# Expert-token gather: one scratch copy of the normalised rows with a masked row index, and the release of the activation buffer to expert weights 6 and 7

A Trainium2 kernel in raw Bass, reviewed for correctness before it was run.

## The reference

~~~python
import numpy as np
import jax
import jax.numpy as jnp
def _softmax(x, axis=-1):
    return jax.nn.softmax(x, axis=axis)
def _gelu(x):
    return jax.nn.gelu(x, approximate=True)
def _silu(x):
    return jax.nn.silu(x)
def _sigmoid(x):
    return jax.nn.sigmoid(x)
def _layernorm(x, axis=-1, eps=1e-05):
    m = jnp.mean(x, axis=axis, keepdims=True)
    v = jnp.var(x, axis=axis, keepdims=True)
    return (x - m) / jnp.sqrt(v + eps)
def _scatter_add(tgt, idx, src, axis=0):
    return tgt.at[idx].add(src)
def _segment_sum(src, seg, n):
    return jax.ops.segment_sum(src, seg, n)
kernel_name = 'mk_perceiver_d1_seqx_r2_bcdeb9'
def setup_inputs(seed: int=0):
    np.random.seed(seed)
    _w = jnp.asarray
    def _rec_inputs():
        import jax
        import jax.numpy as jnp
        _rk = jax.random.key(seed)
        x = 7.22e-05 + 1 * jax.random.normal(jax.random.fold_in(_rk, 1), (16, 64, 512), jnp.float32)
        _lenS = 64 - jax.random.randint(jax.random.fold_in(_rk, 7), (16,), 0, max(1, 64 // 4) + 1, jnp.int32)
        _lenS2 = 1601 - jax.random.randint(jax.random.fold_in(_rk, 8), (16,), 0, max(1, 1601 // 4) + 1, jnp.int32)
        _ctx_1024P = jax.random.normal(jax.random.fold_in(_rk, 11), (16, 16, 512), jnp.float32)
        _ctx_1024c = jax.random.dirichlet(jax.random.fold_in(_rk, 511), 0.3 * jnp.ones((16,), jnp.float32), (16, 1601))
        _ctx_1024t = jnp.einsum('bsk,bkd->bsd', _ctx_1024c, _ctx_1024P)
        _ctx_1024t = _ctx_1024t * jax.lax.rsqrt(jnp.mean(jnp.square(_ctx_1024t)) + 1e-12) * 0.953939
        ctx_1024 = 4.13588e-05 + 0.999923 * (_ctx_1024t + 0.3 * jax.random.normal(jax.random.fold_in(_rk, 611), (16, 1601, 512), jnp.float32))
        _validS = jnp.arange(64)[None, :] < _lenS[:, None]
        _validS2 = jnp.arange(1601)[None, :] < _lenS2[:, None]
        _causal = jnp.tril(jnp.ones((64, 64), dtype=bool))
        mask_1x1xSxS2_ik0 = jnp.where(jnp.broadcast_to(_validS2[0:1, None, None, :], (1, 1, 64, 1601)), 0, 1).astype(jnp.int32)
        return (x, ctx_1024, mask_1x1xSxS2_ik0)
    x, ctx_1024, mask_1x1xSxS2_ik0 = _rec_inputs()
    def _L0_xattn_setup():
        import jax, jax.numpy as jnp
        import numpy as np
        D_MODEL = 512
        H = 16
        D_K = D_MODEL // H
        NEG = -1000000000.0
        key = jax.random.key(seed)
        ks = jax.random.split(key, 7)
        B, S = (4, 1024)
        q = jax.random.normal(ks[0], (B, S, D_MODEL), dtype=jnp.float32)
        k = jax.random.normal(ks[1], (B, S, D_MODEL), dtype=jnp.float32)
        v = jax.random.normal(ks[2], (B, S, D_MODEL), dtype=jnp.float32)
        mask = jnp.tril(jnp.ones((S, S), dtype=jnp.int32))[None, None, :, :]
        scale = 0.02
        w_q = jax.random.normal(ks[3], (D_MODEL, D_MODEL), dtype=jnp.float32) * scale
        w_k = jax.random.normal(ks[4], (D_MODEL, D_MODEL), dtype=jnp.float32) * scale
        w_v = jax.random.normal(ks[5], (D_MODEL, D_MODEL), dtype=jnp.float32) * scale
        w_o = jax.random.normal(ks[6], (D_MODEL, D_MODEL), dtype=jnp.float32) * scale
        return {'q': q, 'k': k, 'v': v, 'mask': mask, 'w_q': w_q, 'w_k': w_k, 'w_v': w_v, 'w_o': w_o}
    _L0_xattn_all = _L0_xattn_setup()
    _L0_xattn_in = {k: v for k, v in _L0_xattn_all.items() if k in ('w_q', 'w_k', 'w_v', 'w_o')}
    del _L0_xattn_all
    def _L0_attn_setup():
        import jax, jax.numpy as jnp
        import numpy as np
        B, N, C = (2, 1024, 512)
        H = 16
        HD = C // H
        R = 16
        LORA_SCALE = 32.0 / R
        ATTN_SCALE = HD ** (-0.5)
        key = jax.random.key(seed)
        ks = jax.random.split(key, 10)
        s = lambda fan_in: 1.0 / np.sqrt(fan_in)
        return {'x': jax.random.normal(ks[0], (B, N, C), dtype=jnp.float32), 'w_qkv': jax.random.normal(ks[1], (C, 3 * C), dtype=jnp.float32) * s(C), 'b_qkv': jax.random.normal(ks[2], (3 * C,), dtype=jnp.float32) * 0.02, 'a_q': jax.random.normal(ks[3], (HD, R), dtype=jnp.float32) * s(HD), 'b_q': jax.random.normal(ks[4], (R, HD), dtype=jnp.float32) * 0.02, 'a_v': jax.random.normal(ks[5], (HD, R), dtype=jnp.float32) * s(HD), 'b_v': jax.random.normal(ks[6], (R, HD), dtype=jnp.float32) * 0.02, 'w_proj': jax.random.normal(ks[7], (C, C), dtype=jnp.float32) * s(C), 'b_proj': jax.random.normal(ks[8], (C,), dtype=jnp.float32) * 0.02}
    _L0_attn_all = _L0_attn_setup()
    _L0_attn_in = {k: v for k, v in _L0_attn_all.items() if k in ('w_qkv', 'b_qkv', 'a_q', 'b_q', 'a_v', 'b_v', 'w_proj', 'b_proj')}
    del _L0_attn_all
    def _L0_ffn_setup():
        import jax, jax.numpy as jnp
        import numpy as np
        B, S, D, DO = (4, 1024, 512, 512)
        E, K = (20, 2)
        key = jax.random.key(seed)
        ks = jax.random.split(key, 6)
        sc_d = 1.0 / np.sqrt(D)
        sc_h = 1.0 / np.sqrt(D // 4)
        return {'x': jax.random.normal(ks[0], (B, S, D), jnp.float32), 'wg1': jax.random.normal(ks[1], (D, D // 4), jnp.float32) * sc_d, 'bg1': jnp.zeros((D // 4,), jnp.float32), 'wg2': jax.random.normal(ks[2], (D // 4, 2 * E), jnp.float32) * sc_h, 'bg2': jnp.zeros((2 * E,), jnp.float32), 'We': jax.random.normal(ks[3], (E, D, DO), jnp.float32) * sc_d, 'be': jnp.zeros((E, DO), jnp.float32)}
    _L0_ffn_all = _L0_ffn_setup()
    _L0_ffn_in = {k: v for k, v in _L0_ffn_all.items() if k in ('wg1', 'bg1', 'wg2', 'bg2', 'We', 'be')}
    del _L0_ffn_all
    return {'x': x, 'ctx_1024': ctx_1024, 'mask_1x1xSxS2_ik0': mask_1x1xSxS2_ik0, 'L0_xattn_w_q': _L0_xattn_in['w_q'], 'L0_xattn_w_k': _L0_xattn_in['w_k'], 'L0_xattn_w_v': _L0_xattn_in['w_v'], 'L0_xattn_w_o': _L0_xattn_in['w_o'], 'L0_attn_w_qkv': _L0_attn_in['w_qkv'], 'L0_attn_b_qkv': _L0_attn_in['b_qkv'], 'L0_attn_a_q': _L0_attn_in['a_q'], 'L0_attn_b_q': _L0_attn_in['b_q'], 'L0_attn_a_v': _L0_attn_in['a_v'], 'L0_attn_b_v': _L0_attn_in['b_v'], 'L0_attn_w_proj': _L0_attn_in['w_proj'], 'L0_attn_b_proj': _L0_attn_in['b_proj'], 'L0_ffn_wg1': _L0_ffn_in['wg1'], 'L0_ffn_bg1': _L0_ffn_in['bg1'], 'L0_ffn_wg2': _L0_ffn_in['wg2'], 'L0_ffn_bg2': _L0_ffn_in['bg2'], 'L0_ffn_We': _L0_ffn_in['We'], 'L0_ffn_be': _L0_ffn_in['be']}
def reference(x, ctx_1024, mask_1x1xSxS2_ik0, L0_xattn_w_q, L0_xattn_w_k, L0_xattn_w_v, L0_xattn_w_o, L0_attn_w_qkv, L0_attn_b_qkv, L0_attn_a_q, L0_attn_b_q, L0_attn_a_v, L0_attn_b_v, L0_attn_w_proj, L0_attn_b_proj, L0_ffn_wg1, L0_ffn_bg1, L0_ffn_wg2, L0_ffn_bg2, L0_ffn_We, L0_ffn_be):
    import jax
    import jax.numpy as jnp
    def _L0_xattn_ref(q, k, v, mask, w_q, w_k, w_v, w_o):
        import jax, jax.numpy as jnp
        import numpy as np
        D_MODEL = 512
        H = 16
        D_K = D_MODEL // H
        NEG = -1000000000.0
        B, S, _ = q.shape
        def proj(x, w):
            return (x @ w.T).reshape(B, -1, H, D_K).transpose(0, 2, 1, 3)
        query = proj(q, w_q)
        key_ = proj(k, w_k)
        value = proj(v, w_v)
        scores = jnp.einsum('bhqd,bhkd->bhqk', query, key_) / jnp.sqrt(jnp.asarray(D_K, dtype=query.dtype))
        scores = jnp.where(mask == 0, jnp.asarray(NEG, dtype=scores.dtype), scores)
        attn = jax.nn.softmax(scores, axis=-1)
        out = jnp.einsum('bhqk,bhkd->bhqd', attn, value)
        out = out.transpose(0, 2, 1, 3).reshape(B, -1, H * D_K)
        return out @ w_o.T
    def _L0_attn_ref(x, w_qkv, b_qkv, a_q, b_q, a_v, b_v, w_proj, b_proj):
        import jax, jax.numpy as jnp
        import numpy as np
        B, N, C = (2, 1024, 512)
        H = 16
        HD = C // H
        R = 16
        LORA_SCALE = 32.0 / R
        ATTN_SCALE = HD ** (-0.5)
        Bb, Nn, Cc = x.shape
        qkv = (x @ w_qkv + b_qkv).reshape(Bb, Nn, 3, H, HD).transpose(2, 0, 3, 1, 4)
        q, k, v = (qkv[0], qkv[1], qkv[2])
        q = q + jnp.einsum('bhnr,rd->bhnd', jnp.einsum('bhnd,dr->bhnr', q, a_q), b_q) * LORA_SCALE
        v = v + jnp.einsum('bhnr,rd->bhnd', jnp.einsum('bhnd,dr->bhnr', v, a_v), b_v) * LORA_SCALE
        attn = jax.nn.softmax(jnp.einsum('bhnd,bhmd->bhnm', q, k) * ATTN_SCALE, axis=-1)
        out = jnp.einsum('bhnm,bhmd->bhnd', attn, v)
        out = out.transpose(0, 2, 1, 3).reshape(Bb, Nn, Cc)
        return out @ w_proj + b_proj
    def _L0_ffn_ref(x, wg1, bg1, wg2, bg2, We, be):
        import jax, jax.numpy as jnp
        import numpy as np
        B, S, D, DO = (4, 1024, 512, 512)
        E, K = (20, 2)
        Bv, Sv, Dv = x.shape
        xf = x.reshape(-1, Dv)
        h = jax.nn.gelu(xf @ wg1 + bg1, approximate=False)
        logits = (xf @ 0.0 + (h @ wg2 + bg2))[:, :E] if False else (h @ wg2 + bg2)[:, :E]
        probs = jax.nn.softmax(logits, axis=-1)
        top_vals, top_idx = jax.lax.top_k(probs, K)
        N = xf.shape[0]
        gates = jnp.zeros((N, E), xf.dtype).at[jnp.arange(N)[:, None], top_idx].set(top_vals)
        def body(y, eb):
            We_e, be_e, g_e = eb
            return (y + g_e[:, None] * (xf @ We_e + be_e), None)
        y0 = jnp.zeros((N, be.shape[-1]), xf.dtype)
        y, _ = jax.lax.scan(body, y0, (We, be, gates.T))
        return y.reshape(Bv, Sv, -1)
    x = x + _L0_xattn_ref(_layernorm(x, axis=-1), ctx_1024, ctx_1024, mask_1x1xSxS2_ik0, L0_xattn_w_q, L0_xattn_w_k, L0_xattn_w_v, L0_xattn_w_o)
    x = x + _L0_attn_ref(_layernorm(x, axis=-1), L0_attn_w_qkv, L0_attn_b_qkv, L0_attn_a_q, L0_attn_b_q, L0_attn_a_v, L0_attn_b_v, L0_attn_w_proj, L0_attn_b_proj)
    x = x + _L0_ffn_ref(_layernorm(x, axis=-1), L0_ffn_wg1, L0_ffn_bg1, L0_ffn_wg2, L0_ffn_bg2, L0_ffn_We, L0_ffn_be)
    return x
_drawn_inputs = setup_inputs
def setup_inputs(seed=0):
    import zlib
    import numpy as np
    out = dict(_drawn_inputs(seed))
    spreads = {'L0_ffn_bg1': (0.0, 0.1), 'L0_ffn_bg2': (0.0, 0.1), 'L0_ffn_be': (0.0, 0.441)}
    factors = {'L0_xattn_w_q': 4.128, 'L0_xattn_w_k': 3.399}
    for name, (base, spread) in spreads.items():
        noise = np.random.default_rng([zlib.crc32(name.encode()), seed]).standard_normal(out[name].shape)
        drawn = base * np.exp(spread * noise) if base else spread * noise
        out[name] = jnp.asarray(drawn.astype(out[name].dtype))
    for name, factor in factors.items():
        out[name] = (out[name] * factor).astype(out[name].dtype)
    return out
~~~

## The kernel before

This version passed the check below.

Parts that the change does not touch are left out, as marked.

~~~python
import concourse.bass as bass
from concourse import mybir
from contextlib import ExitStack
class Tally:
    def __init__(self, sem):
        self.sem, self.n = sem, 0
    def on(self, ins):
        self.n += 1
        ins.then_inc(self.sem, 1)
        return ins
def perceiver(nc, t, out):
    f32, f32r, i32, u32 = mybir.dt.float32, mybir.dt.float32r, mybir.dt.int32, mybir.dt.uint32
    ALU, ACT, AX = mybir.AluOpType, mybir.ActivationFunctionType, mybir.AxisListType
    NB, D, T, CW, PW, NC_, E, X8 = 16, 512, 1024, 400, 112, 5, 20, 15
    EPS = 1e-5
    SCALE = 32.0 ** -0.5
    R, X, EARLY, SPLIT, BLOCKS = 8, 11, 5, 9, 35
    LAST, LEAD = E + X8, 96
    root = ExitStack()
    with root:
        def sem(name):
            return root.enter_context(nc.semaphore(name))
        def sb(name, shape, dt=f32, es=root):
            return es.enter_context(nc.sbuf_tensor(name, shape, dt))
        banks = root.enter_context(nc.psum_tensor("bank", [128, 8, 512], f32))
# ... lines 26 to 70 left out
        fl, cm, rows, fr, frow = zero[:, 0:16], zero[:, 16:16 + NC_], zero[:, 24:28], zero[0:NC_, 32:33], zero[0:1, 64:96]
        xn = raw[:, 1, 0:2, :]
        xt = [sb(f"xt{j}", [128, 4, 512], f32r, first) for j in range(2)]
        first.close()
# ... lines 75 to 85 left out
        bro = sb("bro", [128, D + 4 * 4 + 40])
        g1 = [sb(f"g1{j}", [128, 4, 128], f32r) for j in range(2)]
        gw = sb("gw", [128, 24])
        nbias = sb("nbias", [128, 8])
        bl = sb("bl", [128, 8])
        bproj, bcol, bg2 = bro[:, 0:D], bro[:, D:D + 16], bro[:, D + 16:D + 36]
        mid = ExitStack()
        kT = sb("kT", [128, 4, T], f32, mid)
        wh.append([sb(f"wh2{j}", [128, 4, D], f32r, mid) for j in range(2)])
        v2 = sb("v2", [128, 8, D], f32, mid)
        q2 = sb("q2", [128, 4, T], f32, mid)
        p2b = sb("p2b", [128, 8, 2, 64], f32, mid)
        pt2 = raw[:, 1].rearrange("p k n -> p (k n)").rearrange("p (s t q) -> p s t q", s=2, t=8)
        mx2 = sb("mx2", [128, 2, 16], f32, mid)
        ls2 = sb("ls2", [128, 3, 16], f32, mid)
        wh.append([sb(f"wh3{j}", [128, 4, D], f32r, mid) for j in range(2)])
        mid.close()
        xm = sb("xm", [128, 2, D])
        hx = xm[:, :, :].rearrange("p j n -> p (j n)")
        be = sb("be", [128, D])
        hT = sb("hT", [128, T])
        pr = sb("pr", [128, 8, E])
        gt = sb("gt", [128, 8, 32])
        mg = sb("mg", [128, 8, 8])
        mi = sb("mi", [128, 8, 8], u32)
        sg = sb("sg", [128, 8])
        gT = sb("gT", [128, 2, 128])
        gmg = sb("gmg", [128, 2, 8])
        warm = sb("warm", [128, 1])
        rb = sb("rb", [128, 16])
        tab = sb("tab", [128, BLOCKS])
        tok = sb("tok", [128, BLOCKS], u32)
        m12 = sb("m12", [128, 2, 8, E])
        selx = mbd[:, :, :].rearrange("p j n -> p (j n)")[:, 0:9 * E].rearrange("p (i e) -> p i e", e=E)
        sel = [selx[:, 0:4, :], selx[:, 5:9, :]]
        pre = sb("pre", [128, 9, E])
        sl2 = sb("sl2", [128, 8, E])
        at_pos, over, ahead = [hT[:, 320 * j:320 * j + 320].rearrange("p (c i e) -> p c i e", c=2, i=8) for j in range(3)]
        sf = sb("sf", [128, 2, 8])
        extra = sb("extra", [128, 2, 8])
        si = sb("si", [128, 2, 16], u32)
        sm = sb("sm", [E, 10])
        orep = sb("orep", [E, 128])
        ob = sb("ob", [1, 20])
        jc = sb("jc", [1, 15, E])
        jf = sb("jf", [1, 16])
        ji = sb("ji", [1, 16], i32)
        cs2 = sb("cs2", [128, 576])
        wr = sb("wr", [128, 4, 4, D])
        xi = sb("xi", [128, X, D])
        xall = acc[:, 0:8 * D].rearrange("p (i n) -> p i n", i=8)
        blk_in = hT[:, 0:16 * BLOCKS].rearrange("p (j b) -> p j b", j=16)
        p2 = [xall[:, 6:8, :].rearrange("p i n -> p (i n)").rearrange("p (t b k) -> p t b k", t=8, b=2), p2b[:, :, :, :]]
        g1raw = xall[:, 5, :].rearrange("p (k n) -> p k n", k=4)
        yo = [xm[:, 0, :], xm[:, 1, :], hT[:, 0:D], hT[:, D:T]]
        yga = wr[:, 0:4].rearrange("p r (a c) n -> p (r a) c n", c=2)
        xflat = [v[:, :, :].rearrange("p k n -> p (k n)") for v in xu]
        row_in = xflat[1][:, 2048:4096].rearrange("p (j r) -> p j r", j=16)
        put_in = [v.rearrange("p k n -> p (k n)")[:, 0:8 * 36].rearrange("p (j b) -> p j b", j=8) for v in g1]
        xo = [xflat[1][:, j * 1024:(j + 1) * 1024].rearrange("p (h k n) -> p h k n", h=2, k=4) for j in range(2)]
        wraws = [raw[:, r] for r in range(2)] + [wr[:, r] for r in range(4)]
        wraws += [acc[:, j * 2048:(j + 1) * 2048].rearrange("p (k n) -> p k n", k=4) for j in range(2)]
        wsplit = [[v[:, :, :] for v in wh[1]], [v[:, :, :] for v in wh[0]],
                  [xflat[0][:, j * 2048:(j + 1) * 2048].rearrange("p (k n) -> p k n", k=4) for j in range(2)]]
        upper, ones = cs2[:, 0:128], cs2[:, 128:256]
        tri, ks, beyond = cs2[0:E, 256:296], cs2[0:E, 300:307], cs2[0:E, 308:348]
        place1, iota, b128 = cs2[:, 360:376], cs2[:, 376:504], cs2[:, 504:504 + BLOCKS]
        no_place = cs2[:, 539:539 + BLOCKS]
        names = """d_cst d_k1 d_x0 d_x1 d_ctx d_cap d_xn d_raw0 d_raw1 d_par
            v_own p_ids v_ids g_rstd v_mv v_var v_xn p_xt a_xt v_xt a_w v_w p_q a_q g_own g_w
            a_ctx v_ctx p_k a_k v_k p_v a_v p_s v_max a_exp v_pt d_sh p_pv v_o v_cap v_cor a_cor v_rl g_pn v_dg p_dg  v_lora s_bar
            a_h v_h g_h p_o v_x1 s_redo v_r g_r g_ln a_nx p_n a_n v_n2 p_wl a_wl v_wl p_bl v_bl p_qd a_qd v_qd
            p_kT a_kT p_v2 a_v2 a_w2 v_w2 g_we g_xb p_sc v_sm a_e2 v_rl2 g_p2 p_t2 a_t2 p_a2 a_h2 v_h2 p_pj v_x2 p_n2 a_n2
            d_g1 d_gate a_g1 v_g1 p_g1 a_gelu p_lg g_rt a_le v_rt p_cnt v_row v_put p_tab v_tok v_ji
            g_gt p_gT a_gT p_be v_y g_xi a_we v_we a_wx v_wx p_xo a_xo v_xo p_y a_y v_out d_out
            """.split()
        S = {n: sem(n) for n in names}
        d_we = [sem(f"d_we{i}") for i in range(R)]
        d_xi = [sem(f"d_xi{i}") for i in range(X)]
        d_yo = [sem(f"d_yo{i}") for i in range(4)]
        d_ga = [sem(f"d_ga{i}") for i in range(8)]
        d_x = (S["d_x0"], S["d_x1"])
        d_raw = (S["d_raw0"], S["d_raw1"])
        BARRIER = 5
        REDONE = BARRIER + 48
# ... lines 171 to 218 left out
        def tensor(pe):
# ... lines 220 to 241 left out
            def turn_x(i):
                pe.wait_ge(S["d_cst"], 16)
                pe.wait_ge(S["v_xn"], i + 1)
                for ready in freed("x", i):
                    pe.wait_ge(*ready)
                turn4(pe, at("x", i), lambda k: xn[:, i % 2, k * 128:(k + 1) * 128]).then_inc(S["p_xt"], 1)
            def queries(m):
                pe.wait_ge(S["v_xt"], m // 4 * 4 + 4)
# ... lines 250 to 443 left out
            def finish():
# ... lines 445 to 468 left out
                def turn_norm(i):
# ... lines 470 to 472 left out
                    elif i == 1:
                        pe.wait_ge(S["v_wl"], 1)
                    turn4(pe, pb[3 + i % 2], lambda k: xall[:, i, k * 128:(k + 1) * 128]).then_inc(S["p_n"], 1)
                def queries2(hf, m):
                    pe.wait_ge(S["v_n2"], 4 * hf + 4)
# ... lines 478 to 557 left out
                def dense(what, i):
# ... lines 559 to 569 left out
                    elif what == "n2":
                        pe.wait_ge(S["a_nx"], 8 + i + 1)
                        pe.wait_ge(S["a_t2"], 2 * min(step_of["n2", i] - 1, 7) + i % 2 + 1)
                        if i >= 2:
                            pe.wait_ge(S["v_n2"], 8 + i - 1)
                        turn4(pe, pb[bank_of("n2", i)], lambda k: xall[:, i, k * 128:(k + 1) * 128]).then_inc(S["p_n2"], 1)
                    elif what == "ga":
                        pe.wait_ge(S["v_n2"], 14)
# ... lines 578 to 631 left out
                def turn_tokens(n):
                    if n >= LAST:
                        return
                    pe.wait_ge(d_xi[n % X], 16 * (n // X + 1))
                    if n >= 2:
                        pe.wait_ge(S["v_xo"], n - 1)
# ... lines 638 to 644 left out
                for j in range(16):
                    pe.wait_ge(S["v_put"], j // 8 + 1)
                    pe.wait_ge(S["v_row"], j // 4 + 2)
                    last = pe.matmul(pb[3][:, 0:36], row_in[:, j, :], put_in[j // 8][:, j % 8], start=(j == 0), stop=(j == 15))
                last.then_inc(S["p_tab"], 1)
                pe.wait_ge(S["v_rt"], 5)
                for a in range(2):
# ... lines 652 to 686 left out
                while guards:
                    guards.pop().__exit__(None, None, None)
                pe.wait_ge(S["a_gT"], 1)
                biases(range(8))
# ... lines 691 to 693 left out
            with pe.Else():
# ... lines 695 to 700 left out
                while guards:
                    guards.pop().__exit__(None, None, None)
                redo()
                finish()
# ... lines 705 to 712 left out
        STEPS = len(beside)
# ... lines 714 to 745 left out
        def scalar(act):
# ... lines 747 to 876 left out
            while guards:
                if len(guards) == 1:
                    redo()
                guards.pop().__exit__(None, None, None)
            act.drain().then_inc(S["s_bar"], 1)
            act.wait_ge(S["s_bar"], BARRIER)
# ... lines 883 to 911 left out
            weight_lora(0, 1)
            norm(0, 0, xall[:, 0, :])
            norm(1, 1, xall[:, 1, :])
            weight_lora(0, 2)
            weight_lora(0, 3)
            norm(2, 2, xall[:, 2, :])
            norm(3, 3, xall[:, 3, :])
            norm(4, 4, xall[:, 4, :])
            norm_hi(0)
            norm_hi(1)
            norm(5, 5, xall[:, 5, :])
            norm_hi(2)
            norm_hi(3)
            norm(6, 6, xall[:, 6, :])
            act.wait_ge(d_raw[0], 64)
            copy(wh[2][0][:, :, :], raw[:, 0]).then_inc(S["a_w2"], 1)
            norm(7, 7, xall[:, 7, :])
            queries2(0, 0)
            for i in range(4, 8):
# ... lines 931 to 970 left out
            def norms(step):
                for i in range(8):
                    if norm_at[i] == step:
                        norm(8 + i, i, xall[:, i, :])
            for step in range(STEPS):
                if step < 8:
# ... lines 977 to 1055 left out
            while guards:
                guards.pop().__exit__(None, None, None)
        def vector(dve):
            own = Tally(S["v_own"])
# ... lines 1060 to 1079 left out
            def variance(i, n):
                dve.wait_ge(own.sem, own.n)
                dve.tensor_scalar(rstd[:, i:i + n], mv[:, i:i + n, 1], EPS, None, ALU.add).then_inc(S["v_var"], 1)
            def norm(i, dst):
                return dve.tensor_scalar(dst, x_sb[:, i, :], mv[:, i, 0:1], rstd[:, i:i + 1], ALU.subtract, ALU.mult)
# ... lines 1085 to 1094 left out
            def scaled(i, n):
                dve.wait_ge(S["g_rstd"], i // 4 + 1)
                own.on(dve.tensor_scalar(rstd[:, i:i + n], rstd[:, i:i + n], rows[:, 1:2], None, ALU.mult))
                dve.wait_ge(own.sem, own.n)
            def apply_x(i):
                if i >= 2:
                    dve.wait_ge(S["p_xt"], i - 1)
                norm(i, xn[:, i % 2, :]).then_inc(S["v_xn"], 1)
            def turn_x(i):
                dve.wait_ge(S["a_xt"], i + 1)
# ... lines 1105 to 1144 left out
            def o_more(n, b):
                s = n % 2
                for p8 in range(8):
                    k = 8 * (n - 16) + p8
                    if k:
                        dve.wait_ge(S["p_dg"], k)
                    dve.tensor_scalar(zero[:, :], ident, cor[:, s, p8:p8 + 1], None,
                                      ALU.mult).then_inc(S["v_dg"], 1)
                dve.wait_ge(S["p_dg"], 8 * (n - 15))
# ... lines 1154 to 1192 left out
            def row_scales():
                dve.wait_ge(S["p_ids"], 1)
                own.on(dve.tensor_scalar(cm, pb[3][:, 0:NC_], 0.0, None, ALU.not_equal))
                dve.wait_ge(own.sem, own.n)
                own.on(dve.tensor_reduce(rows[:, 0:1], cm, AX.X, ALU.max))
                dve.wait_ge(own.sem, own.n)
                dve.tensor_scalar(rows[:, 1:2], rows[:, 0:1], SCALE, None, ALU.mult)
                own.on(dve.tensor_scalar(rows[:, 2:3], rows[:, 0:1], -1.0, 1.0, ALU.mult, ALU.add))
                dve.wait_ge(own.sem, own.n)
                dve.tensor_scalar(fl[:, 1:NC_], cm[:, 1:NC_], rows[:, 2:3], None, ALU.max).then_inc(S["v_ids"], 1)
            def lora_folds():
                dve.wait_ge(S["p_ids"], 4)
# ... lines 1205 to 1315 left out
            with dve.If(counted[0] > 1):
# ... lines 1317 to 1324 left out
                while guards:
                    guards.pop().__exit__(None, None, None)
                redo()
            with dve.Else():
# ... lines 1329 to 1334 left out
            def stat(i):
# ... lines 1336 to 1338 left out
                dve.wait_ge(own.sem, own.n)
                own.on(dve.tensor_scalar(rstd[:, i:i + 1], mv[:, i:i + 1, 1], EPS, None, ALU.add))
                dve.tensor_scalar(nbias[:, i:i + 1], mv[:, i:i + 1, 0], -1.0, None, ALU.mult).then_inc(S["v_r"], 1)
            def first_lo(i):
                dve.wait_ge(S["a_h"], i + 1)
# ... lines 1344 to 1349 left out
            def queries2(hf, m):
                dve.wait_ge(S["p_qd"], 4 * hf + m + 1)
                dve.wait_ge(S["v_bl"], 1)
                dve.tensor_scalar(q2[:, m, hf * 512:(hf + 1) * 512], pb[bank_of("qd", 4 * hf + m)][:, :],
                                  bl[:, m:m + 1], None, ALU.add).then_inc(S["v_qd"], 1)
            def norm_lo(i):
                dve.wait_ge(S["a_n"], i + 1)
# ... lines 1357 to 1454 left out
            def we_lo(n):
# ... lines 1456 to 1459 left out
                ins.then_inc(S["v_we"] if n < E else S["v_wx"], 1)
            def chain(ins):
                own.on(ins)
                dve.wait_ge(own.sem, own.n)
            def second_maxima(h):
                t, wide = slice(4 * h, 4 * h + 4), [128, 4, E]
                dve.wait_ge(S["p_lg"], h + 1)
                chain(dve.tensor_tensor(pr[:, t, :], pb[7 - h][:, 0:4 * E].rearrange("p (i e) -> p i e", e=E),
                                        bg2.unsqueeze(1).to_broadcast(wide), ALU.add))
                for i in range(4 * h, 4 * h + 4):
# ... lines 1470 to 1473 left out
                dve.wait_ge(own.sem, own.n)
                chain(dve.tensor_tensor(m12[:, :, t, :], iota20.unsqueeze(1).unsqueeze(1).to_broadcast([128, 2, 4, E]),
                                        mi[:, t, 0:2].rearrange("p i c -> p c i").unsqueeze(3).to_broadcast([128, 2, 4, E]),
                                        ALU.is_equal))
                chain(dve.tensor_tensor(sel[h], m12[:, 0, t, :], m12[:, 1, t, :], ALU.add))
            dve.memset(pre[:, 0, :], 0.0)
            second_maxima(0)
            chain(dve.tensor_copy(pre[:, 1, :], sel[0][:, 0, :]))
            for i in range(1, 3):
                chain(dve.tensor_tensor(pre[:, i + 1, :], pre[:, i, :], sel[0][:, i, :], ALU.add))
            own.on(dve.tensor_tensor(selx[:, 4, :], pre[:, 3, :], sel[0][:, 3, :], ALU.add))
            dve.tensor_tensor(pre[:, 4, :], pre[:, 3, :], sel[0][:, 3, :], ALU.add).then_inc(S["v_rt"], 1)
            second_maxima(1)
            dve.tensor_reduce(pre[:, 8, :], selx[:, 4:9, :].rearrange("p i e -> p e i"), AX.X,
                              ALU.add).then_inc(S["v_rt"], 1)
            chain(dve.tensor_tensor(pre[:, 5, :], selx[:, 4, :], sel[1][:, 0, :], ALU.add))
            chain(dve.tensor_tensor(pre[:, 6, :], pre[:, 5, :], sel[1][:, 1, :], ALU.add))
            dve.tensor_tensor(pre[:, 7, :], pre[:, 6, :], sel[1][:, 2, :], ALU.add).then_inc(S["v_rt"], 1)
            dve.wait_ge(S["p_cnt"], 1)
            chain(dve.tensor_copy(sm[0:E, 8:9], pb[3][0:E, 0:1]))
            chain(dve.tensor_scalar(sm[0:E, 0:7], ks, sm[0:E, 8:9], None, ALU.is_lt))
            chain(dve.tensor_reduce(sm[0:E, 9:10], sm[0:E, 0:7], AX.X, ALU.add))
            dve.tensor_scalar(orep[:, :], ones[0:E, :], sm[0:E, 9:10], None, ALU.mult).then_inc(S["v_rt"], 1)
            both = [128, 2, 8, E]
            posv = pb[4][:, 0:160].rearrange("p (i e) -> p i e", e=E).unsqueeze(1).to_broadcast(both)
            dve.wait_ge(S["p_cnt"], 2)
            chain(dve.tensor_tensor(at_pos, m12[:, :, :, :], posv, ALU.mult))
            chain(dve.tensor_reduce(sf[:, :, :], at_pos, AX.X, ALU.add))
            slot = sf[:, :, :].rearrange("p c i -> p (c i)")
            chain(dve.tensor_copy(si[:, 0, :], slot))
            dve.tensor_scalar(si[:, 1, :], si[:, 0, :], 127, None, ALU.bitwise_and).then_inc(S["v_row"], 1)
            own.on(dve.scalar_tensor_tensor(out=over, in0=posv, scalar=128.0, in1=m12[:, :, :, :], op0=ALU.is_ge,
                                            op1=ALU.mult))
            dve.wait_ge(S["v_row"], 1)
            chain(dve.tensor_tensor(rb[:, :], slot, si[:, 1, :], ALU.subtract))
            chain(dve.scalar_tensor_tensor(out=rb[:, :].rearrange("p (c i) -> p c i", c=2),
                                           in0=mi[:, :, 0:2].rearrange("p i c -> p c i"), scalar=128.0,
                                           in1=rb[:, :].rearrange("p (c i) -> p c i", c=2), op0=ALU.mult, op1=ALU.add))
            dve.wait_ge(S["p_cnt"], 3)
            chain(dve.tensor_tensor(ahead.rearrange("p c i e -> p (c i) e"), over.rearrange("p c i e -> p (c i) e"),
                                    pb[5][:, 0:E].unsqueeze(1).to_broadcast([128, 16, E]), ALU.mult))
            chain(dve.tensor_reduce(extra[:, :, :], ahead, AX.X, ALU.add))
            chain(dve.scalar_tensor_tensor(out=rb[:, :], in0=extra[:, :, :].rearrange("p c i -> p (c i)"), scalar=128.0,
                                           in1=rb[:, :], op0=ALU.mult, op1=ALU.add))
            def row_hots(q):
                js = slice(4 * q, 4 * q + 4)
                dve.tensor_tensor(row_in[:, js, :], iota.unsqueeze(1).to_broadcast([128, 4, 128]),
                                  si[:, 1, js].unsqueeze(2).to_broadcast([128, 4, 128]), ALU.is_equal).then_inc(S["v_row"], 1)
            def puts(c):
                js = slice(8 * c, 8 * c + 8)
                dve.tensor_tensor(put_in[c][:, :, 0:BLOCKS], blk_in[:, js, :],
                                  place1[:, js].unsqueeze(2).to_broadcast([128, 8, BLOCKS]), ALU.mult).then_inc(S["v_put"], 1)
            chain(dve.tensor_tensor(blk_in, b128.unsqueeze(1).to_broadcast([128, 16, BLOCKS]),
                                    rb[:, :].unsqueeze(2).to_broadcast([128, 16, BLOCKS]), ALU.is_equal))
            puts(0)
            row_hots(0)
            row_hots(1)
            puts(1)
            row_hots(2)
            row_hots(3)
            dve.wait_ge(S["p_tab"], 1)
            chain(dve.scalar_tensor_tensor(out=tab[:, :], in0=pb[3][:, 0:BLOCKS], scalar=0.0, in1=no_place,
                                           op0=ALU.is_equal, op1=ALU.mult))
            dve.scalar_tensor_tensor(out=tok[:, :], in0=pb[3][:, 0:BLOCKS], scalar=-1.0, in1=tab[:, :],
                                     op0=ALU.add, op1=ALU.add).then_inc(S["v_tok"], 1)
            chain(dve.tensor_copy(ob[:, :], pb[5][0:1, 20:40]))
            chain(dve.tensor_tensor(jc[:, :, :], ob[:, :].unsqueeze(1).to_broadcast([1, 15, E]),
                                    iota[0:1, 0:15].unsqueeze(2).to_broadcast([1, 15, E]), ALU.is_le))
            chain(dve.tensor_reduce(jf[:, 0:15], jc[:, :, :], AX.X, ALU.add))
            chain(dve.tensor_scalar(ji[:, 0:15], jf[:, 0:15], float(E - 1), None, ALU.min))
            dve.tensor_copy(ji[:, 15:16], ob[:, 19:20]).then_inc(S["v_ji"], 1)
            dve.wait_ge(S["a_le"], 2)
            chain(dve.tensor_reduce(sg[:, :], pr[:, :, :], AX.X, ALU.add))
            chain(dve.reciprocal(sg[:, :], sg[:, :]))
            own.on(dve.tensor_tensor(gmg[:, :, :], gmg[:, :, :], sg[:, :].unsqueeze(1).to_broadcast([128, 2, 8]), ALU.mult))
            dve.wait_ge(S["g_gt"], 2)
            dve.tensor_tensor(gt[:, :, 0:E], sl2[:, :, :], sg[:, :].unsqueeze(2).to_broadcast([128, 8, E]),
                              ALU.mult).then_inc(S["v_rt"], 1)
            dve.wait_ge(own.sem, own.n)
            we_lo(1)
            def biases(which):
                for i in which:
                    dve.wait_ge(S["p_be"], i + 1)
                    dve.tensor_tensor(x_sb[:, i, :], x_sb[:, i, :], pb[i % 3][:, :], ALU.add).then_inc(S["v_y"], 1)
            def turn_tokens(n):
                if n >= LAST:
                    return
                dve.wait_ge(S["a_xo"], n + 1)
                rest(xo[1][:, n % 2], kview(pb[5 + n % 2]), xo[0][:, n % 2]).then_inc(S["v_xo"], 1)
            def block_of(n):
                turn_tokens(n + 1)
                if n == 0:
                    we_lo(2)
                if n and n + 2 < LAST:
                    if n + 2 < E:
                        we_lo(n + 2)
                    else:
# ... lines 1571 to 1583 left out
            while guards:
                guards.pop().__exit__(None, None, None)
            biases(range(8))
            for i in range(8):
# ... lines 1588 to 1593 left out
        def gpsimd(pool):
# ... lines 1595 to 1613 left out
            def cross(seg):
                for n in range(16 * seg, 16 * seg + NB):
# ... lines 1616 to 1618 left out
                    for p8 in range(8):
                        pool.wait_ge(S["v_rl"], 4 * n + p8 // 2 + 1)
                        pool.tensor_scalar(frame(p8), frame(p8), rl[:, n % 2, p8:p8 + 1], None,
                                           ALU.mult).then_inc(S["g_pn"], 1)
            weight_lo(wv, raw[:, 0], 3)
# ... lines 1624 to 1632 left out
            while guards:
                if len(guards) == 1:
                    redo()
                guards.pop().__exit__(None, None, None)
            pool.drain().then_inc(S["s_bar"], 1)
            pool.wait_ge(S["s_bar"], BARRIER)
# ... lines 1639 to 1663 left out
                        factors(8 + j, j)
                if i < 8:
                    pool.wait_ge(S["v_rl2"], i + 1)
                    for h in range(2):
                        pv = p2[i % 2][:, 4 * h:4 * h + 4].rearrange("p t b k -> p (t b) k")
                        pool.tensor_tensor(pv, pv, ls2[:, i % 3, 8 * h:8 * h + 8].unsqueeze(2).to_broadcast([128, 8, 64]),
                                           ALU.mult).then_inc(S["g_p2"], 1)
                if i in (6, 7):
                    pool.wait_ge(S["a_we"], 1)
                    pool.wait_ge(d_we[0], 16)
                    for k in (2 * (i - 6), 2 * (i - 6) + 1):
                        ins = pool.tensor_tensor(wsplit[0][1][:, k, :], wraws[0][:, k, :],
                                                 wsplit[0][0][:, k, :].bitcast(f32), ALU.subtract)
                    if i == 7:
                        ins.then_inc(S["g_we"], 1)
            pool.wait_ge(S["p_a2"], 8)
            pool.wait_ge(S["p_v2"], 8)
            pool.memset(xi[:, :, :], 0.0).then_inc(S["g_xi"], 1)
            pool.memset(gt[:, :, :], 0.0).then_inc(S["g_gt"], 1)
            pool.wait_ge(S["v_rt"], 2)
            for c in range(2):
                pool.tensor_tensor(gmg[:, c, :], mg[:, :, c], mg[:, :, 0], ALU.subtract)
            pool.tensor_tensor(pr[:, :, :], pr[:, :, :], mg[:, :, 0:1].to_broadcast([128, 8, E]),
                               ALU.subtract).then_inc(S["g_rt"], 1)
            pool.wait_ge(S["g_gt"], 1)
            pool.wait_ge(S["a_le"], 2)
            alone(pool.tensor_tensor(sl2[:, :, :], m12[:, 0, :, :], m12[:, 1, :, :], ALU.add))
            pool.tensor_tensor(sl2[:, :, :], sl2[:, :, :], pr[:, :, :], ALU.mult).then_inc(S["g_gt"], 1)
            def load_tokens(n):
                if n >= X:
                    pool.wait_ge(S["p_xo"], n - X + 1)
                pool.indirect_dma_start(out=xi[:, n % X, :], out_offset=None, in_=t["xn"][:, :],
                                        in_offset=bass.IndirectOffsetOnAxis(ap=tok[:, n:n + 1], axis=0),
                                        bounds_check=2 * T + BLOCKS - 1, oob_is_err=False).then_inc(d_xi[n % X], 16)
            def block_of(n):
                if n + X - 1 <= E:
                    load_tokens(n + X - 1)
                elif n + X - 1 < LAST:
                    with pool.If(more > n + X - 2 - E):
                        load_tokens(n + X - 1)
                pool.wait_ge(S["a_y"], n + 1)
                pool.indirect_dma_start(out=t["ys"][:, :],
                                        out_offset=bass.IndirectOffsetOnAxis(ap=tok[:, n:n + 1], axis=0),
                                        in_=yo[n % 4], in_offset=None, bounds_check=2 * T + BLOCKS - 1,
                                        oob_is_err=False).then_inc(d_yo[n % 4], 16)
            pool.wait_ge(S["g_xi"], 1)
            pool.wait_ge(S["d_xn"], 272)
            pool.wait_ge(S["v_tok"], 1)
            for n in range(X - 1):
                load_tokens(n)
            pool.wait_ge(S["v_ji"], 1)
            more = pool.value_load(ji[0:1, 15:16], min_val=0, max_val=X8)
            for n in range(E):
                block_of(n)
            for j in range(X8):
                guards.append(pool.If(more > j))
                guards[-1].__enter__()
                block_of(E + j)
            while guards:
                guards.pop().__exit__(None, None, None)
        def sync(sp):
            counted = []
            xv = t["x"].rearrange("(i b) q d -> i (b q) d", b=2)
            sp.dma_start(raw[:, 1, 0:2], t["wk"][:, 0:2]).then_inc(d_raw[0], 16)
            sp.dma_start(craw[:, 0:2, :], t["ctx"][0, 0][:, 0:2]).then_inc(S["d_ctx"], 16)
            sp.dma_start(raw[:, 1, 2:4], t["wk"][:, 2:4]).then_inc(d_raw[1], 16)
            sp.dma_start(craw[:, 2:4, :], t["ctx"][0, 0][:, 2:4]).then_inc(S["d_k1"], 16)
            sp.dma_start(cst[:, :], t["cst"]).then_inc(S["d_cst"], 16)
            sp.dma_start(lora[:, :, :], t["lora"]).then_inc(S["d_par"], 16)
            sp.wait_ge(d_raw[0], 16)
            sp.dma_start(raw[:, 0], t["wv"]).then_inc(d_raw[0], 16)
            sp.dma_start(x_sb[:, 0:4, :], xv[0:4].rearrange("i p d -> p i d")).then_inc(d_x[0], 16)
            sp.dma_start(mska, t["rows"]).then_inc(S["d_par"], 16)
            sp.wait_ge(d_raw[1], 16)
            sp.dma_start(wq_in, t["wq"]).then_inc(d_raw[1], 16)
            sp.dma_start(x_sb[:, 4:8, :], xv[4:8].rearrange("i p d -> p i d")).then_inc(d_x[1], 16)
            def chunk_of(seg):
                return sp.value_load(ids[0:1, seg:seg + 1], min_val=0, max_val=4)
            def context(n, b, chunk):
# ... lines 1743 to 1745 left out
                else:
                    sp.dma_start(craw[:, :, :], t["ctx"][b, bass.ds(chunk, 1)].rearrange(
                        "a p k n -> (a p) k n")).then_inc(S["d_ctx"], 16)
            def load_cap(chunk, seg):
                sp.wait_ge(S["v_max"], 128 * seg)
                sp.wait_ge(S["p_pv"], 32 * seg)
                for h in range(2):
                    sp.dma_start(mski[64 * h:64 * h + 64],
                                 t["mask"][bass.ds(chunk, 1)].rearrange("a q k -> (a q) k")).then_inc(S["d_cap"], 16)
                sp.dma_start(excl[:, :], t["excl"][bass.ds(chunk, 1)].rearrange(
                    "a q k -> (a q) k")).then_inc(S["d_cap"], 16)
            def shuffle(n):
# ... lines 1758 to 1794 left out
            cross(0, 0)
            guards = []
            for seg in range(1, NC_):
                guards.append(sp.If(counted[0] > seg))
                guards[-1].__enter__()
                cross(seg, chunk_of(seg))
            while guards:
                if len(guards) == 1:
                    sp.drain().then_inc(S["s_redo"], 1)
                    sp.wait_ge(S["s_redo"], BARRIER)
                    sp.dma_start(x_sb[:, 0:EARLY, :], xv[0:EARLY].rearrange("i p d -> p i d")).then_inc(S["s_redo"], 16)
                    sp.dma_start(w2q_in[0], t["w2q"][:, 0:3]).then_inc(S["s_redo"], 16)
                    sp.dma_start(w2q_in[1], t["w2q"][:, 3]).then_inc(S["s_redo"], 16)
                guards.pop().__exit__(None, None, None)
            sp.drain().then_inc(S["s_bar"], 1)
            sp.wait_ge(S["s_bar"], BARRIER)
            sp.dma_start(raw[:, 0], t["w2k"]).then_inc(d_raw[0], 16)
            sp.dma_start(bro[:, :], t["bro"]).then_inc(S["d_par"], 16)
            sp.dma_start(gw[:, :], t["wg2"]).then_inc(S["d_g1"], 16)
            sp.wait_ge(S["p_wl"], 4)
            sp.dma_start(raw[:, 1], t["w2v"]).then_inc(d_raw[1], 16)
            sp.wait_ge(S["v_w2"], 1)
            sp.dma_start(raw[:, 0], t["wproj"]).then_inc(d_raw[0], 16)
            def load_weight(n):
                if n >= LAST:
                    return
                r = n % R
                if n == 0:
                    sp.wait_ge(S["v_w2"], 2)
                elif n < 6:
                    sp.wait_ge(S["p_a2"], 8)
                elif n < R:
                    sp.wait_ge(S["p_tab"], 1)
                    sp.wait_ge(d_xi[1], 16)
                else:
                    we_split(sp, n - R) if n - R < E else sp.wait_ge(S["v_wx"], n - R - E + 1)
                if n < E:
                    sp.dma_start(wraws[r], t["We"][n].rearrange("k p n -> p k n")).then_inc(d_we[r], 16)
                else:
                    expert = sp.value_load(ji[0:1, n - E:n - E + 1], min_val=0, max_val=E - 1)
                    sp.dma_start(wraws[r], t["We"][bass.ds(expert, 1)].rearrange(
                        "a k p n -> p (a k) n")).then_inc(d_we[r], 16)
            sp.wait_ge(S["p_n"], 8)
            sp.dma_start(g1raw, t["wg1"]).then_inc(S["d_g1"], 16)
            def store_rows(i):
                sp.wait_ge(S["a_nx"], 8 + i + 1)
                for c in range(2):
                    sp.dma_start(t["xn"][c * T + i * 128:c * T + (i + 1) * 128, :], xall[:, i, :]).then_inc(S["d_xn"], 16)
            load_weight(0)
            for i in range(4):
                store_rows(i)
            load_weight(1)
            for j in range(4):
                sp.dma_start(be[32 * j:32 * j + E, :], t["be"]).then_inc(S["d_gate"], 16)
            sp.dma_start(cs2[:, :], t["cs2"]).then_inc(S["d_gate"], 16)
            for n in range(2, 6):
                load_weight(n)
            for i in range(4, 8):
                store_rows(i)
            sp.wait_ge(S["g_xi"], 1)
            sp.dma_start(t["xn"][2 * T:2 * T + BLOCKS, :], xi[0:BLOCKS, 0, :]).then_inc(S["d_xn"], 16)
            for n in (R, 6, 7, R + 1, R + 2):
                load_weight(n)
            def if_more(j, fn, n):
                if n >= LAST:
                    return
                if j < 0:
                    fn(n)
                else:
                    with sp.If(more > j):
                        fn(n)
            def block_of(n):
                if n:
                    if_more(n + 2 + R - E, load_weight, n + 2 + R)
                if n >= E:
                    sp.nop()
            def stores(last):
                for n in range(last - 4, last):
                    sp.wait_ge(d_yo[n % 4], 16 * (n // 4 + 1))
            sp.wait_ge(S["v_ji"], 1)
            more = sp.value_load(ji[0:1, 15:16], min_val=0, max_val=X8)
            for n in range(E):
                block_of(n)
            for j in range(X8):
                guards.append(sp.If(more > j))
                guards[-1].__enter__()
                block_of(E + j)
            stores(LAST)
            for j in range(X8 - 1, -1, -1):
                guards.pop().__exit__(None, None, None)
                with sp.Else():
                    stores(E + j)
# ... lines 1887 to 1899 left out
def kernel(**inputs):
# ... lines 1901 to 1905 left out
    NC, CW, K = 5, 400, 1601
# ... lines 1907 to 1927 left out
    cs2[0:20, 308:328] = _np.diag(19.0 - _np.arange(20))
    cs2[:, 360:376] = 1 + _np.arange(128)[:, None] + 128 * _np.arange(16)
    cs2[:, 376:504] = _np.arange(128)
    cs2[:, 504:539] = 128.0 * _np.arange(35)
# ... lines 1932 to 1943 left out
    lora = _np.stack([_np.tile(v["L0_attn_a_q"].T, (1, 4)), _np.tile(v["L0_attn_b_q"], (1, 4)),
                      _np.tile(v["L0_attn_a_v"].T, (1, 4)), _np.tile(v["L0_attn_b_v"], (1, 4))], 1)
# ... lines 1946 to 1970 left out
    for name, a in arrays.items():
        a = _np.ascontiguousarray(a)
        fed[f"in_{name}"] = a
        t[name] = nc.dram_tensor(f"in_{name}", a.shape, _mybir.dt.from_np(a.dtype), kind="ExternalInput").ap()
    for name, shape in (("xn", (2048 + 35, 512)), ("ys", (2048 + 35, 512))):
        t[name] = nc.dram_tensor(f"scratch_{name}", shape, _mybir.dt.float32, kind="Internal").ap()
    out = nc.dram_tensor("out_0_dram", (16, 64, 512), _mybir.dt.float32, kind="ExternalOutput").ap()
# ... lines 1978 to 1981 left out
~~~

## The change

The normalised rows were stored twice in the DRAM scratch `xn`, so that slot `c*T + token` could serve both the gather and the scatter. This version stores each row once and derives a separate gather index `row` by clearing bit 10 of `tok`; the scatter into `ys` still uses `tok`. With half the stores, the row stores finish sooner. The loads of expert weights 6 and 7 into the space of `xall` are therefore released by the stores' own semaphore, instead of by the routing table and the second gather.

~~~diff
--- before.py
+++ after.py
@@ -114,8 +114,9 @@
         warm = sb("warm", [128, 1])
         rb = sb("rb", [128, 16])
         tab = sb("tab", [128, BLOCKS])
         tok = sb("tok", [128, BLOCKS], u32)
+        row = sb("row", [128, BLOCKS], u32)
         m12 = sb("m12", [128, 2, 8, E])
         selx = mbd[:, :, :].rearrange("p j n -> p (j n)")[:, 0:9 * E].rearrange("p (i e) -> p i e", e=E)
         sel = [selx[:, 0:4, :], selx[:, 5:9, :]]
         pre = sb("pre", [128, 9, E])
@@ -1533,10 +1534,11 @@
             row_hots(3)
             dve.wait_ge(S["p_tab"], 1)
             chain(dve.scalar_tensor_tensor(out=tab[:, :], in0=pb[3][:, 0:BLOCKS], scalar=0.0, in1=no_place,
                                            op0=ALU.is_equal, op1=ALU.mult))
-            dve.scalar_tensor_tensor(out=tok[:, :], in0=pb[3][:, 0:BLOCKS], scalar=-1.0, in1=tab[:, :],
-                                     op0=ALU.add, op1=ALU.add).then_inc(S["v_tok"], 1)
+            chain(dve.scalar_tensor_tensor(out=tok[:, :], in0=pb[3][:, 0:BLOCKS], scalar=-1.0, in1=tab[:, :],
+                                           op0=ALU.add, op1=ALU.add))
+            dve.tensor_scalar(row[:, :], tok[:, :], 0xffff - T, None, ALU.bitwise_and).then_inc(S["v_tok"], 1)
             chain(dve.tensor_copy(ob[:, :], pb[5][0:1, 20:40]))
             chain(dve.tensor_tensor(jc[:, :, :], ob[:, :].unsqueeze(1).to_broadcast([1, 15, E]),
                                     iota[0:1, 0:15].unsqueeze(2).to_broadcast([1, 15, E]), ALU.is_le))
             chain(dve.tensor_reduce(jf[:, 0:15], jc[:, :, :], AX.X, ALU.add))
@@ -1692,9 +1694,9 @@
             def load_tokens(n):
                 if n >= X:
                     pool.wait_ge(S["p_xo"], n - X + 1)
                 pool.indirect_dma_start(out=xi[:, n % X, :], out_offset=None, in_=t["xn"][:, :],
-                                        in_offset=bass.IndirectOffsetOnAxis(ap=tok[:, n:n + 1], axis=0),
+                                        in_offset=bass.IndirectOffsetOnAxis(ap=row[:, n:n + 1], axis=0),
                                         bounds_check=2 * T + BLOCKS - 1, oob_is_err=False).then_inc(d_xi[n % X], 16)
             def block_of(n):
                 if n + X - 1 <= E:
                     load_tokens(n + X - 1)
@@ -1706,9 +1708,9 @@
                                         out_offset=bass.IndirectOffsetOnAxis(ap=tok[:, n:n + 1], axis=0),
                                         in_=yo[n % 4], in_offset=None, bounds_check=2 * T + BLOCKS - 1,
                                         oob_is_err=False).then_inc(d_yo[n % 4], 16)
             pool.wait_ge(S["g_xi"], 1)
-            pool.wait_ge(S["d_xn"], 272)
+            pool.wait_ge(S["d_xn"], 144)
             pool.wait_ge(S["v_tok"], 1)
             for n in range(X - 1):
                 load_tokens(n)
             pool.wait_ge(S["v_ji"], 1)
@@ -1823,10 +1825,9 @@
                     sp.wait_ge(S["v_w2"], 2)
                 elif n < 6:
                     sp.wait_ge(S["p_a2"], 8)
                 elif n < R:
-                    sp.wait_ge(S["p_tab"], 1)
-                    sp.wait_ge(d_xi[1], 16)
+                    sp.wait_ge(S["d_xn"], 144)
                 else:
                     we_split(sp, n - R) if n - R < E else sp.wait_ge(S["v_wx"], n - R - E + 1)
                 if n < E:
                     sp.dma_start(wraws[r], t["We"][n].rearrange("k p n -> p k n")).then_inc(d_we[r], 16)
@@ -1837,21 +1838,22 @@
             sp.wait_ge(S["p_n"], 8)
             sp.dma_start(g1raw, t["wg1"]).then_inc(S["d_g1"], 16)
             def store_rows(i):
                 sp.wait_ge(S["a_nx"], 8 + i + 1)
-                for c in range(2):
-                    sp.dma_start(t["xn"][c * T + i * 128:c * T + (i + 1) * 128, :], xall[:, i, :]).then_inc(S["d_xn"], 16)
+                sp.dma_start(t["xn"][i * 128:(i + 1) * 128, :], xall[:, i, :]).then_inc(S["d_xn"], 16)
             load_weight(0)
             for i in range(4):
                 store_rows(i)
             load_weight(1)
             for j in range(4):
                 sp.dma_start(be[32 * j:32 * j + E, :], t["be"]).then_inc(S["d_gate"], 16)
             sp.dma_start(cs2[:, :], t["cs2"]).then_inc(S["d_gate"], 16)
-            for n in range(2, 6):
+            for n in range(2, 5):
                 load_weight(n)
-            for i in range(4, 8):
+            for i in range(4, 7):
                 store_rows(i)
+            load_weight(5)
+            store_rows(7)
             sp.wait_ge(S["g_xi"], 1)
             sp.dma_start(t["xn"][2 * T:2 * T + BLOCKS, :], xi[0:BLOCKS, 0, :]).then_inc(S["d_xn"], 16)
             for n in (R, 6, 7, R + 1, R + 2):
                 load_weight(n)
~~~

## The check

The check is the build for the chip, then a run in the instruction-level simulator with its race detector on. The run must end, and the outputs must be finite and agree with the reference within bounds. The ways it can end:

A. it passes
B. a data race: two accesses to the same memory (SBUF, PSUM or DRAM) that nothing orders, a PSUM bank conflict among them
C. a semaphore race: a wait that different increments can meet, or an increment or clear that is not ordered with a wait and can change what the wait sees
D. deadlock or hang: instructions wait on each other for ever, whether the build finds the cycle, the simulator stops, or the run times out
E. NaN or inf turns up in an output or on the way
F. wrong values: finite, but they differ from the reference by more than the check allows
G. a read of memory that was never written or still holds another tile's data, or an access out of bounds
H. the build refuses the kernel: no space, an operand or instruction that the hardware rules do not allow, or a check of the builder such as low-precision accumulation
I. the chip stops the program with an error

## The review, before the run

**Index arithmetic.** `0xffff - T` is 0xFBFF. Slots 0..1023 are unchanged and 1024..2047 lose 1024. The table of empty places is partly hidden. If an empty place gives 2048+b with b < 35, as the scratch shape and bounds suggest, bit 10 is clear and it keeps its row. Rows 1024..2047 of `xn` are now unwritten, but no index names them. `bitwise_and` on u32 with an integer immediate already occurs with 127. The Trainium skill's page on DVE scalar operands says raw-bit AND is exact.

**`tok` and `row`.** `tok` is chained through `own`, so `row` reads it after completion. `v_tok` fires on `row`, so the pool sees both. Safe.

**`d_xn` counts.** Eight calls of `store_rows` with one DMA each give 128, and the zero rows add 16, making 144. Both waits ask for the full total, so no partial DMA increment can satisfy them. Safe.

**SBUF space and aliasing.** `row` adds 140 bytes per partition after `mid.close()`. The tensors after that point total about 76.5 KB, against 86.3 KB for `mid`, so the peak does not grow. The shift moves `wr` and `xi` by about 160 bytes. `sl2` still straddles the `kT`/`wh2` boundary, `wr` still covers `wh2`, `v2` and `q2`, and `xi` still covers `q2` through the first `wh3`. No new overlap pair appears.

**SP order.** `load_weight(5)` now comes after `store_rows(6)`. Its wait, `p_a2 >= 8`, does not depend on later SP work. No cycle.

**Reuse of `xall` by weights 6 and 7 (least trust).** `wraws[6]` and `wraws[7]` are the halves of `acc`, that is `xall[:, 0:4]` and `xall[:, 4:8]`. Two parties read each `xall[:, i]`:
- the row store, `sp.dma_start(t["xn"][i * 128:...], xall[:, i, :])`;
- the PE transpose in `dense("n2", i)`, `turn4(pe, ..., lambda k: xall[:, i, k * 128:(k + 1) * 128]).then_inc(S["p_n2"], 1)`.

The old waits covered both. `p_tab` follows the routing counts, which need the gate logits and hence every n2 transpose. `d_xi[1]` follows the pool's wait on all stores.

The new wait, `sp.wait_ge(S["d_xn"], 144)`, covers only the stores. For tile 7, `store_rows(7)` and the n2 transpose both start from `a_nx >= 16`. They are siblings, and neither waits for the other. The transpose also waits for `a_t2` and `v_n2 >= 14`, so it may start later than the store.

The other waits SP passes before `load_weight(7)` do not help:
- `g_xi` comes after `p_a2 >= 8`, `p_v2 >= 8` and the pool's `factors(8 + j, j)`, all of which precede the last norm.
- `load_weight(R)` calls `we_split(sp, 0)`. Its body is hidden, but expert 0's split is signalled by `a_we`, for which the pool already waits at step 6, and by `g_we` during attention step 7.
- Nothing visible on SP waits for `p_n2`, `a_n2`, `v_n2` or anything downstream of tile 7's transpose.

So the DMA write of expert 7's weights into `xall[:, 4:8]` is unordered with at least the PE read of `xall[:, 7]`. Tiles 0..3 under `wraws[6]` are probably covered, since PE likely runs their transposes before the last projection that feeds `a_nx` 16. In time, the DMA latency would often hide the overlap and the values could come out right. A detector that needs an ordering edge would still report it.

**Numerics.** Each gather returns the same row contents as before, so no change is expected.

The remaining doubt is whether `we_split` or another hidden line supplies the missing edge.

A 0.15, B 0.74, C 0.01, D 0.02, E 0.01, F 0.02, G 0.03, H 0.02, I 0.00

Forecast: B

## The result

The version failed with a data race.

~~~text
RaceCondition: Single-core race (core 0)
WRITE(acc) without proper synchronization with prior op READ(acc) which is PE instruction #3953, but this WRITE is only synchronized with PE instructions through #3940. The current op is SDMA packets on HWDGE queue of SP (qSPDynamicHW) engines 0,1,2,3,4,5,6,7,8,9,10,11,12,13,14,15 (#316 on engine 0).
Prior Instruction I-23136 :  PE Matmult wait:S[v_n2]>=14 out=[dt.float32@bank_set+1536:[[4096, 128], [1, 128]]] in=[dt.float32@cst_set:[[384, 128], [1, 128]], dt.float32@acc_set+3584:[[4352, 128], [1, 128]]] start_tensor_calc=True stop_tensor_calc=True is_transpose=True tile_size=(128, 128) tile_position=(0, 0) 
Current Instruction I-2100 :  SP DMACopy wait:S[d_xn]>=144 out=[dt.float32@acc_set+2048:[[4352, 128], [512, 4], [1, 512]]] in=[dt.float32@in_We_set+1835008:[[512, 128], [65536, 4], [1, 512]]] queue=qSPDynamicHW mode=Copy oob_is_err=True cce_op=AluOpType.bypass single_packet=False ant_dge_precooked=True  update:S[d_we7]+=16
  Fi
~~~

## The repair

A later version passed the same check. Against the failing version:

~~~diff
--- before.py
+++ after.py
@@ -1821,18 +1821,19 @@
                 if n >= LAST:
                     return
                 r = n % R
                 if n == 0:
                     sp.wait_ge(S["v_w2"], 2)
                 elif n < 6:
                     sp.wait_ge(S["p_a2"], 8)
                 elif n < R:
                     sp.wait_ge(S["d_xn"], 144)
+                    sp.wait_ge(S["p_n2"], 8)
                 else:
                     we_split(sp, n - R) if n - R < E else sp.wait_ge(S["v_wx"], n - R - E + 1)
                 if n < E:
                     sp.dma_start(wraws[r], t["We"][n].rearrange("k p n -> p k n")).then_inc(d_we[r], 16)
                 else:
                     expert = sp.value_load(ji[0:1, n - E:n - E + 1], min_val=0, max_val=E - 1)
                     sp.dma_start(wraws[r], t["We"][bass.ds(expert, 1)].rearrange(
                         "a k p n -> p (a k) n")).then_inc(d_we[r], 16)
             sp.wait_ge(S["p_n"], 8)
~~~

## Why

The fault is the release condition for expert weights 6 and 7, in `load_weight`.

The failing version replaced the pair `sp.wait_ge(S["p_tab"], 1)` and `sp.wait_ge(d_xi[1], 16)` with `sp.wait_ge(S["d_xn"], 144)`. The destination `wraws[7]` is columns 2048 to 4095 of `acc`, which is `xall[:, 4:8]`.

The message can be decoded exactly:
- The write goes to `acc_set+2048`, with four runs of 512. 2048 = 4 × 512, so it covers `xall[:, 4]` to `xall[:, 7]`.
- Its source offset is 1835008 = 7 × 512 × 512, so it is expert 7's weights. The update `d_we7` agrees.
- The read starts at `acc_set+3584` = 7 × 512 and is 128 columns long, so it is `xall[:, 7, 0:128]`.
- It is a PE transpose waiting for `v_n2` >= 14. In `dense`, branch `"n2"`, the wait is `8 + i - 1`, which is 14 at i = 7. This is the k = 0 transpose of tile 7.

In the printed code each normalised tile has two readers. One is the store in `store_rows(i)`; the other is the transpose in `dense("n2", i)`. Both wait for `a_nx` to reach `8 + i + 1`, and neither waits for the other.

The count 144 is 8 × 16 for the row stores plus 16 for the zero rows. It proves that the DMA reader has finished; it does not prove that PE has finished its transposes. The tool states the gap: the write is synchronised with PE only through #3940, and the read is #3953. SP's other waits before this load did not reach that far either.

The old pair covered both readers. `p_tab` is raised by PE after the routing counts, which depend on the gate logits and so on the n2 transposes. `d_xi[1]` rises only after the pool has passed its waits on all of `d_xn` and on `v_tok`, which the vector engine raises after its own wait on `p_tab`. So both old waits carried the PE edge, and removing the two together removed it.

The repair adds `sp.wait_ge(S["p_n2"], 8)` after the `d_xn` wait. Each n2 `turn4` raises `p_n2` once, so 8 means that all eight tiles have been transposed. Together the two waits cover both readers before weights 6 and 7 are written. This is a cure: it adds the missing order between the read and the write, and the version passed. It is also an earlier release than `p_tab`, so it keeps the aim of the change.

The repair leaves the rest of the change as it was: the `row` index, the single store per tile, the smaller `d_xn` count, and the new place of `load_weight(5)`. None of these causes the race.

Some things are not settled. The run does not show which semaphore path gave PE coverage through #3940. The printed report concerns weight 7 only. The tool calls the read the prior op, so the order was unproven rather than shown reversed, and no output values from this run are printed. Restoring `p_tab` in place of `p_n2` should also close the gap (not run).

## On a chip

It could do harm on a chip: the Trainium skill's architecture overview says engines run in parallel and synchronise only through semaphores, and nothing orders this DMA write after the transpose. If the transpose of tile 7 ran late, it would read expert weights as activations and corrupt the gate logits and routing of those tokens. Whether the timing would ever allow that is not run.

## The review in hindsight

The review was right. The step that decided it was listing both readers of each `xall[:, i]`, the row store and the PE transpose, and then asking which of them `d_xn` covers: "They are siblings, and neither waits for the other." It then went through SP's remaining waits (`g_xi`, `we_split`, `p_a2`) and found no visible PE edge after the n2 transposes. It named the same pair that the tool reported, expert 7's weights against the PE read of `xall[:, 7]`.

It left open whether hidden lines such as `we_split` might supply the edge, and the run shows that they do not. Its statement that tiles 0..3 are "probably covered" was marked as probable. No real flaw stands out.

## What to carry to other kernels

When a change swaps the wait that releases a buffer for an earlier one, list every reader of that buffer on every engine and check that the new wait follows each of them. A wait that looks indirect, such as one on a later table or gather, may have carried the order for a reader that it does not name. A semaphore raised by one reader's completion does not by itself prove that a sibling that started from the same producer has finished. Check that each independent reader has a wait that follows it, and that the counts cover all tiles.
